# A change to a kernel

A Trainium2 kernel in Tile for eight cores. Each change is traced through the code before it is run; then its result is given, and at the end why.

## The inputs

From the reference program:

~~~python
kernel_name = 'mk_vit_tower_d1_tok_img768_r4_17e925'
~~~

The reference program's inputs, by name, type and shape, before any split over the cores:

~~~text
x: bfloat16 [64, 224, 224, 3]
L0_tok_W: bfloat16 [3840, 192]
L0_tok_b: bfloat16 [192]
L0_attn_w_attn: bfloat16 [192, 576]
L0_attn_b_attn: bfloat16 [576]
L0_attn_w_proj: bfloat16 [192, 192]
L0_attn_b_proj: bfloat16 [192]
L0_attn_rel_emb: bfloat16 [511, 16]
L0_ffn_Wqk: bfloat16 [192, 384]
L0_ffn_bqk: bfloat16 [384]
L0_ffn_Wv: bfloat16 [3, 192, 64]
L0_ffn_bv: bfloat16 [3, 64]
L0_ffn_conv_w: bfloat16 [64, 1, 3]
L0_ffn_conv_b: bfloat16 [64]
L0_ffn_glob: bfloat16 [4, 64]
L0_ffn_pos_bias: bfloat16 [64, 64]
L0_ffn_Wg1: bfloat16 [192, 32]
L0_ffn_bg1: bfloat16 [32]
L0_ffn_Wg2: bfloat16 [32, 3]
L0_ffn_bg2: bfloat16 [3]
L0_ffn_Wp: bfloat16 [192, 192]
L0_ffn_bp: bfloat16 [192]
~~~

## The kernel

This version passes the check below. Parts that the changes do not touch are left out, as marked.

~~~python
from concourse import mybir
BF = mybir.dt.bfloat16
F32 = mybir.dt.float32
FR = mybir.dt.float32r
AF = mybir.ActivationFunctionType
OP = mybir.AluOpType
AX = mybir.AxisListType
def input_shard_spec():
    return {"x": (("core_a", "core_b", "hbm"), None, None, None)}
def kernel(tc, ins, outs):
    nc = tc.nc
    V, S, G, PE = nc.vector, nc.scalar, nc.gpsimd, nc.tensor
    x, out = ins["x"], outs[0]
    NP = 4
    with (
        tc.sbuf_pool(name="cst", bufs=1) as cst,
        tc.sbuf_pool(name="big", bufs=1) as big,
        tc.sbuf_pool(name="wk", bufs=2) as wk,
        tc.sbuf_pool(name="st2", bufs=1) as st2,
        tc.psum_pool(name="psS", bufs=1) as psS,
        tc.psum_pool(name="psY", bufs=1) as psY,
        tc.psum_pool(name="psF", bufs=2) as psF,
        tc.psum_pool(name="psP", bufs=1) as psP,
    ):
        cur = [None]
        turn = [0]
        def mmt(shape=(128, 512), dt=F32):
            turn[0] += 1
            pool = cur[0] or (psF, psF, psP)[turn[0] % 3]
            return pool.tile(list(shape), dt, name="mm", tag="mm")
        st_cm = tc.sbuf_pool(name="st", bufs=1)
        st = st_cm.__enter__()
        Wt = st.tile([128, 2, 5, 576], BF, name="Wt")
        xs = [[st.tile([112, 8, 336], BF, name=f"xs{h}{q}") for q in range(2)] for h in range(2)]
# ... lines 35 to 42 left out
        def load192(name, src, cols, eng):
            r1 = cst.tile([128, cols], BF, name=name + "_r1")
            r2 = cst.tile([128, cols], BF, name=name + "_r2")
            eng.dma_start(out=r1[:], in_=src[0:128, :])
            eng.dma_start(out=r2[0:64, :], in_=src[128:192, :])
            eng.dma_start(out=r2[64:128, :], in_=src[128:192, :])
            return r1, r2
        rows = cst.tile([16, 192], BF, name="rows")
        G.memset(rows[:], 0.0)
        rel = cst.tile([98, 2, 16], BF, name="rel")
        G.memset(rel[:], 0.0)
        ident = cst.tile([128, 128], BF, name="ident")
        G.memset(ident[:], 1.0)
        G.affine_select(out=ident[:], in_=ident[:], pattern=[[1, 128]], compare_op=OP.is_equal, fill=0.0, base=0, channel_multiplier=-1)
# ... lines 57 to 69 left out
        wv1 = cst.tile([128, 3, 64], BF, name="wv_r1")
        wv2 = cst.tile([128, 3, 64], BF, name="wv_r2")
# ... lines 72 to 77 left out
        def loadb(name, src, n):
            t = cst.tile([98, n], BF, name=name)
            nc.sync.dma_start(out=t[:], in_=src.broadcast_to([98, n]))
            return t
# ... lines 82 to 86 left out
        msk = cst.tile([128, 4], F32, name="msk")
        for i, (d, e) in enumerate(((16, 0), (16, 1), (8, 0), (8, 1))):
            V.tensor_reduce(out=msk[:, i:i + 1], in_=ident[:].rearrange("p (a e d) -> p a e d", e=2, d=d)[:, :, e, :], axis=AX.XY, op=OP.add)
        ones = cst.tile([128, 128], BF, name="ones")
        V.memset(ones[:], 1.0)
        onesA = cst.tile([128, 128], BF, name="onesA")
        V.memset(onesA[:], 0.0)
        V.memset(onesA[0:64, :], 1.0)
        onesAB = cst.tile([128, 2], BF, name="onesAB")
# ... lines 96 to 98 left out
        nhalf = cst.tile([98, 4], F32, name="nhalf")
        V.memset(nhalf[:], -0.5)
        zer = cst.tile([128, 192], BF, name="zer")
        V.memset(zer[:], 0.0)
        I1 = cst.tile([128, 192], FR, name="I1")
        I2A = cst.tile([128, 192], FR, name="I2A")
        I2B = cst.tile([128, 192], FR, name="I2B")
# ... lines 106 to 108 left out
        V.tensor_copy(I2A[0:64, 128:192], ident[0:64, 0:64])
        V.tensor_copy(I2B[64:128, 128:192], ident[64:128, 64:128])
        xT = st2.tile([128, 6, 8, 14, 14], BF, name="xT")
        xr = [st.tile([112, 14, 384], BF, name=f"xr{h}") for h in range(2)]
        n = 0
        for h in range(2):
            for q in range(2):
                rv = xr[h][:, 7 * q:7 * q + 7].rearrange("p g (i e) -> p g i e", i=8)
# ... lines 117 to 124 left out
                for c in range(3):
                    tp = mmt((128, 7, 112), BF)
                    for g in range(7):
                        PE.transpose(tp[:, g, :], xr[h][:, 7 * q + g].rearrange("p (u c) -> p c u", c=3)[:, c], ident[0:112, 0:112])
                    dst = xT[:, h * 3 + c, :, 7 * q:7 * q + 7, :]
                    src = tp[:].rearrange("p g (b i) -> p b g i", b=8)
                    if n % 2 == 0:
                        V.tensor_copy(dst, src)
# ... lines 133 to 135 left out
        wM = [[st2.tile([128, 576], BF, name=f"wM{h}{i}") for i in range(2)] for h in range(2)]
        wL = [st.tile([128, 2, 576], BF, name=f"wL{h}") for h in range(2)]
        wR = [st.tile([128, 2, 576], BF, name=f"wR{h}") for h in range(2)]
        for h in range(2):
            w = [Wt[:, h, s] for s in range(5)]
            s12 = st.tile([128, 576], F32, name=f"s12_{h}")
            s34 = st.tile([128, 576], F32, name=f"s34_{h}")
            V.tensor_add(s12[:], w[1], w[2])
            G.tensor_add(s34[:], w[3], w[4])
            V.tensor_add(s12[:], s12[:], w[0])
            V.tensor_add(s12[:], s12[:], s34[:])
# ... lines 147 to 150 left out
        pb = mmt()
# ... lines 152 to 154 left out
        bc = cst.tile([128, 32], F32, name="bc")
        V.tensor_copy(bc[:], pb[:, 0:32])
        def bcol(i, t):
            return bc[:, 16 * t + i:16 * t + i + 1]
        bqm = cst.tile([128, 2, 2], F32, name="bqm")
        for t in range(2):
            for e in range(2):
                V.tensor_mul(bqm[:, t, e:e + 1], bcol(0, t), msk[:, e:e + 1])
        def lost_sets():
            for h in range(2):
                er = 0 if h == 0 else 13
                rest = slice(1, 14) if h == 0 else slice(0, 13)
                allr = slice(0, 14)
                lost = (2, 4) if h == 0 else (1, 3)
                sets = [(h, Wt[:, h, s], allr) for s in lost]
                for i, s in enumerate((3, 4)):
                    sets.append((2, wL[h][:, i], rest if s in lost else allr))
                for i, s in enumerate((1, 2)):
                    sets.append((3, wR[h][:, i], rest if s in lost else allr))
                for c in range(3):
                    for i, (sd, w_, rr) in enumerate(sets):
                        xk = xT[:, 3 * h + c]
                        z = xk[:, :, rr, er] if sd < 2 else xk[:, :, 0 if sd == 2 else 13, rr]
                        yield sd, w_[:, 192 * c:192 * c + 192], rr, z, h == 0 and c == 0 and i == 0, h == 1 and c == 2 and i == 5
        Cs1 = cst.tile([128, 4, 8, 14], F32, name="Cs1")
        Cs2 = cst.tile([128, 4, 4, 14], F32, name="Cs2")
# ... lines 181 to 193 left out
        hT = [big.tile([128, 588], FR, name=f"h_{p}") for p in range(NP)]
        def embed(p):
            h_ = hT[p]
            mats = [(k, i, wM[k // 3][i][:, 192 * (k % 3):192 * (k % 3) + 192]) for k in range(6) for i in range(2)]
            I_ = mmt()
            for n_, (k, i, w_) in enumerate(mats):
                PE.matmul(I_[:, 0:392], lhsT=w_[:, 0:128], rhs=xT[:, k, 2 * p:2 * p + 2], start=n_ == 0, stop=n_ == 11)
            V.tensor_scalar(out=h_[:, 0:392].rearrange("p (b i j) -> p b i j", b=2, i=14), in0=I_[:, 0:392].rearrange("p (b j i) -> p b i j", b=2, i=14), scalar1=bcol(6, 0), scalar2=None, op0=OP.add)
            yield
            J_ = mmt()
            for n_, (k, i, w_) in enumerate(mats):
                for ab in range(2):
                    PE.matmul(J_[64 * ab:64 * ab + 64, 0:196], lhsT=w_[:, 128:192], rhs=xT[:, k, 2 * p + ab], start=n_ == 0, stop=n_ == 11)
            S.activation(out=h_[:, 392:588].rearrange("p (i j) -> p i j", i=14), in_=J_[:, 0:196].rearrange("p (j i) -> p i j", i=14), func=AF.Identity, bias=bcol(6, 1))
            if p == 0:
                yield
            hv1 = h_[:, 0:392].rearrange("p (b i j) -> p b i j", b=2, i=14)
            hv2 = h_[:, 392:588].rearrange("p (i j) -> p i j", i=14)
            for s in range(4):
                for hv, cs in ((hv1, Cs1[:, s, 2 * p:2 * p + 2]), (hv2, Cs2[:, s, p])):
                    a = hv[..., 13 * s, :] if s < 2 else hv[..., 13 * (s - 2)]
                    (V if p == 0 and hv is hv1 else G).tensor_sub(a, a, cs)
            yield
# ... lines 217 to 221 left out
        def make(name, r1, r2, cols, center):
            k1 = cst.tile([128, cols], BF, name=name + "_k1") if center else r1
            kA = cst.tile([128, cols], BF, name=name + "_kA")
            kB = cst.tile([128, cols], BF, name=name + "_kB")
            G.memset(kA[64:128, :], 0.0)
            G.memset(kB[0:64, :], 0.0)
            if not center:
                G.tensor_copy(kA[0:64, :], r2[0:64])
                G.tensor_copy(kB[64:128, :], r2[64:128])
                return k1, kA, kB
            for c0 in range(0, cols, 288):
                c1 = min(cols, c0 + 288)
                w = c1 - c0
                pm = mmt()
                PE.matmul(pm[:, 0:w], lhsT=ones[:], rhs=r1[:, c0:c1], start=True, stop=False)
                PE.matmul(pm[:, 0:w], lhsT=onesA[:], rhs=r2[:, c0:c1], start=False, stop=True)
                V.scalar_tensor_tensor(out=k1[:, c0:c1], in0=pm[:, 0:w], scalar=-1.0 / 192, in1=r1[:, c0:c1], op0=OP.mult, op1=OP.add)
                V.scalar_tensor_tensor(out=kA[0:64, c0:c1], in0=pm[0:64, 0:w], scalar=-1.0 / 192, in1=r2[0:64, c0:c1], op0=OP.mult, op1=OP.add)
                V.scalar_tensor_tensor(out=kB[64:128, c0:c1], in0=pm[64:128, 0:w], scalar=-1.0 / 192, in1=r2[64:128, c0:c1], op0=OP.mult, op1=OP.add)
            return k1, kA, kB
        def second(name, W, c0):
            k1, kA, kB = W
            t = cst.tile([128, 3, 128], BF, name=name + "_P")
            cs = slice(c0 + 128, c0 + 192)
            G.memset(t[:], 0.0)
            G.tensor_copy(t[:, 0, 0:64], k1[:, cs])
            G.tensor_copy(t[:, 1, 64:128], k1[:, cs])
            G.tensor_copy(t[0:64, 2, 0:64], kA[0:64, cs])
            G.tensor_copy(t[64:128, 2, 64:128], kB[64:128, cs])
            return t
        Watt = make("watt", watt1[:], watt2[:], 576, True)
        Pq, Pk = second("aq", Watt, 0), second("ak", Watt, 192)
        rel8 = cst.tile([98, 2, 8, 16], BF, name="rel8")
# ... lines 255 to 259 left out
        relT = cst.tile([128, 2, 196], F32, name="relT")
        for t in range(2):
            V.tensor_scalar(out=relT[:, t], in0=pr[:, 0:196], scalar1=bcol(1, t), scalar2=None, op0=OP.add)
        vaug = [cst.tile([98, 2, 12, 17], BF, name=f"vaug{i}") for i in range(4)]
        vaf = [cst.tile([98, 2, 3, 65], BF, name=f"vaf{i}") for i in range(4)]
# ... lines 265 to 268 left out
        ra = cst.tile([98, 8, 24], F32, name="ra")
        rf = cst.tile([98, 8, 6], F32, name="rf")
        def lin(W, P, c0, r1, r2, p1, p2, mid=None):
            k1, kA, kB = W
            PE.matmul(p1, lhsT=k1[:, c0:c0 + 128], rhs=r1, start=True, stop=False)
            if mid is not None:
                mid()
            PE.matmul(p1[:, 0], lhsT=kA[:, c0:c0 + 128], rhs=r2, start=False, stop=False)
            PE.matmul(p1[:, 1], lhsT=kB[:, c0:c0 + 128], rhs=r2, start=False, stop=True)
            PE.matmul(p2, lhsT=P[:, 0], rhs=r1[:, 0], start=True, stop=False)
            PE.matmul(p2, lhsT=P[:, 1], rhs=r1[:, 1], start=False, stop=False)
            PE.matmul(p2, lhsT=P[:, 2], rhs=r2, start=False, stop=True)
        def v1v(t):
            return t[:, 0:392].rearrange("p (b t) -> p b t", b=2)
        def square(h, name):
            sqc[0] += 1
            sq = sql[sqc[0] % len(sql)]
            S.activation(out=sq[:, 0:588], in_=h[:], func=AF.Square)
            return sq
        sql = [cst.tile([128, 618], BF, name=f"sq{i}") for i in range(3)]
        sqc = [0]
        hbl = [cst.tile([128, 618], BF, name=f"hb{i}") for i in range(2)]
        for t in sql + hbl:
            G.memset(t[:, 588:618], 0.0)
        def token_sums(o, src, w, wAB, n):
            for f in range(2):
                for b in range(2):
                    PE.matmul(o[:, 2 * f + b], lhsT=src[:, 196 * b + 98 * f:196 * b + 98 * f + n], rhs=w, start=True, stop=False)
                    PE.matmul(o[:, 2 * f + b], lhsT=src[:, 392 + 98 * f:392 + 98 * f + n], rhs=wAB[:, b], start=False, stop=True)
        def rstd_of(s1, s2):
            m = wk.tile([98, 4], F32, name="lm")
            e = wk.tile([98, 4], F32, name="le")
            r = wk.tile([98, 4], F32, name="lr")
            rb = wk.tile([98, 4, 64], BF, name="lrb")
            V.tensor_scalar(out=m[:], in0=s1, scalar1=1.0 / 192, scalar2=None, op0=OP.mult)
            V.tensor_scalar(out=e[:], in0=s2, scalar1=1.0 / 192, scalar2=1e-5, op0=OP.mult, op1=OP.add)
            V.tensor_mul(m[:], m[:], m[:])
            V.tensor_sub(e[:], e[:], m[:])
            G.tensor_tensor(out=r[:], in0=e[:], in1=nhalf[:], op=OP.pow)
            V.tensor_copy(rb[:], r[:].rearrange("p (t o) -> p t o", o=1).broadcast_to([98, 4, 64]))
            return r, rb
        def normalise(h, rb, name):
            p1, p2 = mmt(), mmt()
            for f in range(2):
                for b in range(2):
                    PE.matmul(p1[:, 196 * b + 98 * f:196 * b + 98 * f + 98], lhsT=rb[:, 2 * f + b, 0:1].broadcast_to([98, 128]), rhs=ident[0:98, 0:98], start=True, stop=True)
                PE.matmul(p2[:, 98 * f:98 * f + 98], lhsT=rb[:, 2 * f:2 * f + 2].rearrange("p a b -> p (a b)"), rhs=ident[0:98, 0:98], start=True, stop=True)
            n = wk.tile([128, 588], BF, name=name)
            V.tensor_mul(n[:, 0:392], h[:, 0:392], p1[:, 0:392])
            V.tensor_mul(n[:, 392:588], h[:, 392:588], p2[:, 0:196])
            return n[:, 0:392].rearrange("p (b t) -> p b t", b=2), n[:, 392:588]
        ptl = [[cst.tile([98, 2, 324], BF, name=f"pt{i}_{k}") for i in range(n)] for k, n in enumerate((5, 3))]
        ptc = [0, 0]
        for t in ptl[0] + ptl[1]:
            G.memset(t[:, :, 294:324], 0.0)
        def scores(units, scale, kind=0):
            s = psS.tile([98, 4, 512], F32, name="s")
            for r, (k, q) in enumerate(units):
                PE.matmul(s[:, r, 0:196], lhsT=k[:, 0:98], rhs=q, start=True, stop=True)
            for r, (k, q) in enumerate(units):
                PE.matmul(s[:, r, 196:294], lhsT=k[:, 98:196], rhs=q[:, 98:196], start=True, stop=True)
            pts = []
            for r in range(0, len(units), 2):
                ptc[kind] += 1
                pt = ptl[kind][ptc[kind] % len(ptl[kind])]
                S.activation(out=pt[:, :, 0:294], in_=s[:, r:r + 2, 0:294], func=AF.Exp, scale=scale)
                d = pt[:, :, 0:294].rearrange("p r (z t) -> p r z t", z=3)[:, :, 0:3:2]
                G.affine_select(out=d, in_=d, pattern=[[0, 2], [0, 2], [1, 98]], compare_op=OP.is_ge, fill=0.0, base=0, channel_multiplier=-1)
                pts += [pt[:, 0], pt[:, 1]]
            return pts
        def pv(yd, i, pt, va):
            PE.matmul(yd[:, 0, i], lhsT=pt[:, 0:128], rhs=va[:, 0, i], start=True, stop=True)
            PE.matmul(yd[:, 1, i], lhsT=pt[:, 98:226], rhs=va[:, 0, i], start=True, stop=False)
            PE.matmul(yd[:, 1, i], lhsT=pt[:, 196:324], rhs=va[:, 1, i], start=False, stop=True)
        def to_features(tk, name):
            tp = mmt((128, 588), BF)
            for i in range(3):
                for f in range(2):
                    PE.transpose(tp[:, 196 * i + 98 * f:196 * i + 98 * f + 98], tk[:, f, 128 * i:128 * i + 128], ident[0:98, 0:98])
            y = wk.tile([128, 588], BF, name=name)
            S.copy(y[:], tp[:])
            return y[:, 0:392].rearrange("p (b t) -> p b t", b=2), y[:, 392:588]
        def scale_tokens(tk, b, ydh, rr, d):
            nh = 192 // d
            yv = ydh.rearrange("p (f h) d -> p f h d", f=2)
            rv = rr.rearrange("p (f h o) -> p f h o", f=2, o=1)
            for h0, h1, o in ((0, 128 // d, 128 * b), (128 // d, nh, 256 + 64 * b)):
                V.tensor_mul(
                    tk[:, :, o:o + (h1 - h0) * d].rearrange("p f (h d) -> p f h d", d=d),
                    yv[:, :, h0:h1, 0:d],
                    rv[:, :, h0:h1].broadcast_to([98, 2, h1 - h0, d]),
                )
        st_a = {}
        def pre(p):
            h = hT[p]
            sq = square(h, "sq")
            ps = mmt()
            s1 = ps[:, 0:4].rearrange("p (t o) -> p t o", o=1)
            s2 = ps[:, 8:12].rearrange("p (t o) -> p t o", o=1)
            hb = hbl[p % 2]
            G.tensor_copy(hb[:, 0:588], h[:])
            token_sums(s1, hb, ones[:, 0:1], onesAB[:].rearrange("p (a o) -> p a o", o=1), 128)
            token_sums(s2, sq, ones[:, 0:1], onesAB[:].rearrange("p (a o) -> p a o", o=1), 128)
            r, rb = rstd_of(s1[0:98, :, 0], s2[0:98, :, 0])
            yield
            n1, n2 = normalise(h, rb, "n")
            yield
            pq1, pq2 = mmt(), mmt()
            lin(Watt, Pq, 0, n1, n2, v1v(pq1), pq2[:, 0:196])
            Q = []
            for e in range(2):
                a = wk.tile([128, 2, 196], BF, name=f"qa{e}")
                b = wk.tile([128, 196], BF, name=f"qb{e}")
                V.tensor_scalar(out=a[:].rearrange("p b t -> p (b t)"), in0=pq1[:, 0:392], scalar1=bcol(0, 0), scalar2=msk[:, e:e + 1], op0=OP.add, op1=OP.mult)
                S.activation(out=b[:], in_=pq2[:, 0:196], func=AF.Identity, bias=bqm[:, 1, e:e + 1], scale=msk[:, e:e + 1])
                Q.append((a, b))
            yield
            pk1, pk2 = mmt(), mmt()
            lin(Watt, Pk, 192, n1, n2, v1v(pk1), pk2[:, 0:196])
            k1 = wk.tile([128, 2, 196], BF, name="k1")
            k2 = wk.tile([128, 196], BF, name="k2")
            V.tensor_add(k1[:], v1v(pk1), relT[:, 0:1].broadcast_to([128, 2, 196]))
            V.tensor_add(k2[:], pk2[:, 0:196], relT[:, 1])
            yield
            for b in range(2):
                pvv = mmt()
                for hf in range(2):
                    o = pvv[0:98, 192 * hf:192 * hf + 192]
                    ts = slice(98 * hf, 98 * hf + 98)
                    PE.matmul(o, lhsT=n1[:, b, ts], rhs=Watt[0][:, 384:576], start=True, stop=False)
                    PE.matmul(o, lhsT=n2[:, ts], rhs=Watt[1 + b][:, 384:576], start=False, stop=True)
                va = vaug[2 * (p % 2) + b]
                S.copy(va[:].rearrange("p f h d -> p (f h) d")[:, :, 0:16], pvv[0:98, 0:384].rearrange("p (g d) -> p g d", d=16))
                yield
            st_a[p] = (Q, k1, k2)
        st_g = {}
        def attention1(p):
            h = hT[p]
            Q, k1, k2 = st_a[p]
            tk = wk.tile([98, 2, 384], BF, name="yt")
            for b in range(2):
                va = vaug[2 * (p % 2) + b]
                ydt = psY.tile([128, 512], F32, name="ydt")
                yd = ydt[:, 0:408].rearrange("p (f h d) -> p f h d", f=2, h=12)
                jobs = [[(e, j, 2 * j + e, True) for j in range(4)] for e in range(2)]
                jobs.append([(e, 2 * b + i, 8 + 2 * i + e, False) for e in range(2) for i in range(2)])
                for job in jobs:
                    units = []
                    for e, j, hd, t1 in job:
                        rs = slice(32 * j, 32 * j + 32)
                        units.append((k1[rs, b], Q[e][0][rs, b]) if t1 else (k2[rs], Q[e][1][rs]))
                    for (e, j, hd, t1), pt in zip(job, scores(units, 0.25)):
                        pv(yd, hd, pt, va)
                    yield
                rr = ra[:, 2 * p + b]
                ydh = ydt[0:98, 0:408].rearrange("p (g d) -> p g d", d=17)
                V.reciprocal(rr, ydh[:, :, 16])
                scale_tokens(tk, b, ydh, rr, 16)
                yield
            st_y[p] = tk
        st_y = {}
        def project(p):
            h = hT[p]
            y1, y2 = to_features(st_y[p], "yT")
            pr1, pr2 = mmt(), mmt()
            lin(Wpr, Ppr, 0, y1, y2, v1v(pr1), pr2[:, 0:196])
            g = wk.tile([128, 588], FR, name="g")
            V.scalar_tensor_tensor(out=g[:, 0:392], in0=pr1[:, 0:392], scalar=bpj[:, 0:1], in1=h[:, 0:392], op0=OP.add, op1=OP.add)
            V.scalar_tensor_tensor(out=g[:, 392:588], in0=pr2[:, 0:196], scalar=bpj[:, 1:2], in1=h[:, 392:588], op0=OP.add, op1=OP.add)
            st_g[p] = g
            yield
        def gate(a):
            V.tensor_add(a[:], a[:], bg1v)
            pz = wk.tile([98, 4, 3, 32], F32, name="gp")
            for t in range(4):
                V.scalar_tensor_tensor(out=pz[:, t], in0=a[:, t:t + 1, :].broadcast_to([98, 3, 32]), scalar=0.0, in1=wg2v[:, t], op0=OP.max, op1=OP.mult)
            L = wk.tile([98, 4, 3], F32, name="L")
            V.tensor_reduce(out=L[:].rearrange("p t e -> p (t e)"), in_=pz[:].rearrange("p t e j -> p (t e) j"), axis=AX.X, op=OP.add)
            V.tensor_add(L[:], L[:], bg2v)
            m = wk.tile([98, 4], F32, name="gm")
            mb = lambda z: z[:].rearrange("p (t o) -> p t o", o=1).broadcast_to([98, 4, 3])
            def softmax(dst, src, keep=None):
                V.tensor_reduce(out=m[:], in_=src[:], axis=AX.X, op=OP.max)
                V.tensor_sub(dst[:], src[:], mb(m))
                S.activation(out=dst[:], in_=dst[:], func=AF.Exp)
                if keep is not None:
                    V.tensor_mul(dst[:], dst[:], keep[:])
                V.tensor_reduce(out=m[:], in_=dst[:], axis=AX.X, op=OP.add)
                V.reciprocal(m[:], m[:])
                V.tensor_mul(dst[:], dst[:], mb(m))
            g = wk.tile([98, 4, 3], F32, name="gg")
            softmax(g, L)
            c = wk.tile([98, 4, 3], F32, name="gc")
            V.tensor_tensor(out=c[:, :, 0:2], in0=g[:, :, 1:3], in1=g[:, :, 0:1].broadcast_to([98, 4, 2]), op=OP.is_le)
            V.tensor_tensor(out=c[:, :, 2:3], in0=g[:, :, 2:3], in1=g[:, :, 1:2], op=OP.is_le)
            nn = wk.tile([98, 4, 3], F32, name="gn")
            V.tensor_scalar(out=nn[:], in0=c[:], scalar1=-1.0, scalar2=1.0, op0=OP.mult, op1=OP.add)
            kp = wk.tile([98, 4, 3], F32, name="gk")
# ... lines 467 to 469 left out
            w = wk.tile([98, 4, 3], F32, name="gw")
            softmax(w, g, kp)
            return w
        def ffn(p, cc):
# ... lines 474 to 482 left out
            ga = wk.tile([98, 4, 32], F32, name="ga")
# ... lines 484 to 486 left out
            yield
            pq1, pq2 = mmt(), mmt()
            v = v1v(pq1)
            def taps():
                for i, (k1_, kA, kB) in enumerate(Wtap):
                    so, si = (slice(1, 196), slice(0, 195)) if i == 0 else (slice(0, 195), slice(1, 196))
                    PE.matmul(v[:, :, so], lhsT=k1_[:], rhs=n1[:, :, si], start=False, stop=False, skip_group_check=True)
                    PE.matmul(v[:, 0, so], lhsT=kA[:], rhs=n2[:, si], start=False, stop=False, skip_group_check=True)
                    PE.matmul(v[:, 1, so], lhsT=kB[:], rhs=n2[:, si], start=False, stop=False, skip_group_check=True)
            lin(Wqk, Pfq, 0, n1, n2, v, pq2[:, 0:196], mid=taps)
            q1 = wk.tile([128, 2, 196], BF, name="fq1")
            q2 = wk.tile([128, 196], BF, name="fq2")
            V.tensor_scalar(out=q1[:].rearrange("p b t -> p (b t)"), in0=pq1[:, 0:392], scalar1=bq2[:, 0:1], scalar2=None, op0=OP.add)
            V.tensor_scalar(out=q1[0:64, :, 0], in0=q1[0:64, :, 0], scalar1=edge[:, 0:1], scalar2=None, op0=OP.subtract)
            V.tensor_scalar(out=q1[0:64, :, 195], in0=q1[0:64, :, 195], scalar1=edge[:, 1:2], scalar2=None, op0=OP.subtract)
            S.activation(out=q2[:], in_=pq2[:, 0:196], func=AF.Identity, bias=bq2[:, 1:2])
            yield
            pk1, pk2 = mmt(), mmt()
            lin(Wqk, Pfk, 192, n1, n2, v1v(pk1), pk2[:, 0:196])
            k1 = wk.tile([128, 2, 196], BF, name="fk1")
            k2 = wk.tile([128, 196], BF, name="fk2")
            V.tensor_scalar(out=k1[:].rearrange("p b t -> p (b t)"), in0=pk1[:, 0:392], scalar1=bcol(5, 0), scalar2=None, op0=OP.add)
            S.activation(out=k2[:], in_=pk2[:, 0:196], func=AF.Identity, bias=bcol(5, 1))
# ... lines 510 to 526 left out
            tk = wk.tile([98, 2, 384], BF, name="ct")
            pt1 = scores([(k1[64 * r:64 * r + 64, b], q1[64 * r:64 * r + 64, b]) for b in range(2) for r in range(2)], 0.125, 1)
            pt2 = scores([(k2[64 * r:64 * r + 64], q2[64 * r:64 * r + 64]) for r in range(2)], 0.125, 1)
            yield
            for b in range(2):
                ydt = mmt()
                yd = ydt[:, 0:390].rearrange("p (f e d) -> p f e d", f=2, e=3)
                for e in range(2):
                    pv(yd, e, pt1[2 * b + e], vv[b])
                pv(yd, 2, pt2[b], vv[b])
# ... lines 537 to 540 left out
                wr = wk.tile([98, 6], F32, name=f"wr{b}")
# ... lines 542 to 546 left out
            ob = big.tile([98, 2, 384], BF, name=f"ob{p}")
# ... lines 548 to 562 left out
            yield
        def weave(*gens):
            live = [[g, n, 0, pool] for g, n, pool in gens]
            while live:
                e = min(live, key=lambda e: (e[2] + 0.5) / e[1])
                cur[0] = e[3]
                try:
                    next(e[0])
                    e[2] += 1
                except StopIteration:
                    live.remove(e)
                cur[0] = None
        def drain(g):
            for _ in g:
                pass
# ... lines 578 to 580 left out
        bvb = cst.tile([128, 2], BF, name="bvb")
# ... lines 582 to 590 left out
        bpj = cst.tile([128, 2], F32, name="bpj")
# ... lines 592 to 594 left out
        def ffn_weights():
            nonlocal Wqk, Wv, Wp, Wg, WgAB, Pfq, Pfk, Wtap, edge, bq2
            Wqk = make("wqk", wqk1[:], wqk2[:], 384, True)
            Pfq, Pfk = second("fq", Wqk, 0), second("fk", Wqk, 192)
            yield
            pm = mmt()
            PE.matmul(pm[:, 0:32], lhsT=ones[:], rhs=wg1[:], start=True, stop=False)
            PE.matmul(pm[:, 0:32], lhsT=onesA[:], rhs=wg2_[:], start=False, stop=True)
            Wg = cst.tile([128, 34], FR, name="Wg")
            WgAB = cst.tile([128, 2, 34], FR, name="WgAB")
            V.tensor_copy(Wg[:, 32:34], ones[:, 0:2])
            V.tensor_copy(WgAB[:].rearrange("p a b -> p (a b)"), zer[:, 0:68])
            V.tensor_copy(WgAB[0:64, 0, 32:34], ones[0:64, 0:2])
            V.tensor_copy(WgAB[64:128, 1, 32:34], ones[64:128, 0:2])
            V.scalar_tensor_tensor(out=Wg[:, 0:32], in0=pm[:, 0:32], scalar=-1.0 / 192, in1=wg1[:], op0=OP.mult, op1=OP.add)
            V.scalar_tensor_tensor(out=WgAB[0:64, 0, 0:32], in0=pm[0:64, 0:32], scalar=-1.0 / 192, in1=wg2_[0:64], op0=OP.mult, op1=OP.add)
            V.scalar_tensor_tensor(out=WgAB[64:128, 1, 0:32], in0=pm[64:128, 0:32], scalar=-1.0 / 192, in1=wg2_[64:128], op0=OP.mult, op1=OP.add)
            yield
            cw = cst.tile([128, 3, 64], F32, name="cw")
            pcw = mmt()
            cwr = cst.tile([16, 3, 128], BF, name="cwr")
            for j in range(3):
                V.tensor_copy(cwr[:, j, :], ident[0:16, 10 + j:11 + j].broadcast_to([16, 128]))
                PE.matmul(pcw[:, 64 * j:64 * j + 64], lhsT=cwr[:, j, :], rhs=rows[:, 0:64], start=True, stop=True)
            V.tensor_copy(cw[:].rearrange("p a b -> p (a b)"), pcw[:, 0:192])
            yield
            Wtap = []
            for j in (0, 2):
                ks = []
                for i, k in enumerate(Wqk):
                    t = cst.tile([128, 128], BF, name=f"tap{j}_{i}")
                    G.memset(t[:, 64:128], 0.0)
                    G.tensor_mul(t[:, 0:64], k[:, 0:64], cw[:, j, :])
                    ks.append(t)
                Wtap.append(ks)
            for k in Wqk:
                G.tensor_mul(k[:, 0:64], k[:, 0:64], cw[:, 1, :])
            yield
            edge = cst.tile([64, 2], F32, name="edge")
            V.tensor_mul(edge[:, 0:1], bc[0:64, 4:5], bc[0:64, 10:11])
            V.tensor_mul(edge[:, 1:2], bc[0:64, 4:5], bc[0:64, 12:13])
            bq2 = cst.tile([128, 2], F32, name="bq2")
            V.tensor_copy(bq2[:, 0:1], bcol(4, 0))
            V.tensor_copy(bq2[:, 1:2], bcol(4, 1))
            V.tensor_mul(bq2[0:64, 0:1], bq2[0:64, 0:1], bc[0:64, 11:12])
            V.tensor_add(bq2[0:64, 0:1], bq2[0:64, 0:1], edge[:, 0:1])
            V.tensor_add(bq2[0:64, 0:1], bq2[0:64, 0:1], edge[:, 1:2])
            V.tensor_add(bq2[0:64, 0:1], bq2[0:64, 0:1], bc[0:64, 8:9])
            Wv = make("wv", wv1[:].rearrange("p e d -> p (e d)"), wv2[:].rearrange("p e d -> p (e d)"), 192, True)
            yield
            Wp = make("wp", wp1[:], wp2[:], 192, False)
            yield
        Wqk = Wv = Wp = Wg = WgAB = Pfq = Pfk = Wtap = edge = bq2 = None
        bg2v = bg2r[:].rearrange("p (o e) -> p o e", o=1).broadcast_to([98, 4, 3])
        bg1v = bg1r[:].rearrange("p (o e) -> p o e", o=1).broadcast_to([98, 4, 32])
        wg2v = wg2r[:].rearrange("p (o j e) -> p o e j", o=1, e=3).broadcast_to([98, 4, 3, 32])
        bvf = bvr[:].rearrange("p (e d) -> p e d", e=3)
        bpf = bpr[:].rearrange("p (o e) -> p o e", o=1).broadcast_to([98, 2, 192])
        st_cm.__exit__(None, None, None)
        rc_cm = tc.sbuf_pool(name="rc", bufs=1, reuse_waits="tile")
        rc = rc_cm.__enter__()
        recv = [rc.tile([98, 8, 768], BF, name=f"recv{i}") for i in range(NP)]
        o_ = out.rearrange("(r j b) (p h) d -> j b p r (h d)", r=8, j=NP, h=2)
        with tc.collective(replica_groups=[list(range(8))], shared_outs=[r[:] for r in recv], sems=NP) as cc:
            weave((attention1(0), 8, psF), (ffn_weights(), 6, psF), (pre(1), 6, psP), (embed(2), 2, psP))
            weave((attention1(1), 8, psF), (ffn(0, cc), 17, psF), (pre(2), 6, psP), (embed(3), 2, psP))
            weave((attention1(2), 8, psF), (ffn(1, cc), 17, psF), (pre(3), 6, psP))
            weave((attention1(3), 8, psF), (ffn(2, cc), 17, psF))
# ... lines 663 to 665 left out
~~~

## The check

Each version is built for the chip and then run in the instruction-level simulator with its race detector on. The run must end, and the outputs must be finite and agree with the reference within bounds. A version can fail by a data race, a semaphore race, a deadlock, NaN or inf, wrong values, a read of memory that it has not written, or a refusal by the build. The simulator fills memory that was never written with NaN and refuses most reads of bytes that still belong to an earlier tile. Tile gives a tile its slot at its first write; tiles of one tag take their slots in the order in which the code first writes them, while other ready work may be reordered; a deadlock over slots is found when the kernel is built.

## Change 1, to the kernel above

~~~diff
--- before.py
+++ after.py
@@ -17,16 +17,16 @@
         tc.sbuf_pool(name="big", bufs=1) as big,
         tc.sbuf_pool(name="wk", bufs=2) as wk,
         tc.sbuf_pool(name="st2", bufs=1) as st2,
-        tc.psum_pool(name="psS", bufs=1) as psS,
+        tc.psum_pool(name="psS", bufs=3) as psS,
         tc.psum_pool(name="psY", bufs=1) as psY,
         tc.psum_pool(name="psF", bufs=2) as psF,
-        tc.psum_pool(name="psP", bufs=1) as psP,
+        tc.psum_pool(name="psP", bufs=2) as psP,
     ):
         cur = [None]
         turn = [0]
         def mmt(shape=(128, 512), dt=F32):
             turn[0] += 1
-            pool = cur[0] or (psF, psF, psP)[turn[0] % 3]
+            pool = cur[0] or (psF, psP)[turn[0] % 2]
             return pool.tile(list(shape), dt, name="mm", tag="mm")
         st_cm = tc.sbuf_pool(name="st", bufs=1)
         st = st_cm.__enter__()
@@ -85,7 +85,9 @@
         bvr = loadb("bvr", ins["L0_ffn_bv"].rearrange("(o e) d -> o (e d)", o=1), 192)
         bpr = loadb("bpr", ins["L0_ffn_bp"].rearrange("(r c) -> r c", r=1), 192)
         msk = cst.tile([128, 4], F32, name="msk")
-        for i, (d, e) in enumerate(((16, 0), (16, 1), (8, 0), (8, 1))):
+        mskh = cst.tile([128, 8], F32, name="mskh")
+        V.tensor_reduce(out=mskh[:], in_=ident[:].rearrange("p (h d) -> p h d", d=16), axis=AX.X, op=OP.add)
+        for i, d, e in ((2, 8, 0), (3, 8, 1)):
             V.tensor_reduce(out=msk[:, i:i + 1], in_=ident[:].rearrange("p (a e d) -> p a e d", e=2, d=d)[:, :, e, :], axis=AX.XY, op=OP.add)
         ones = cst.tile([128, 128], BF, name="ones")
         V.memset(ones[:], 1.0)
@@ -109,11 +111,11 @@
         V.tensor_copy(I2A[0:64, 128:192], ident[0:64, 0:64])
         V.tensor_copy(I2B[64:128, 128:192], ident[64:128, 64:128])
         xT = st2.tile([128, 6, 8, 14, 14], BF, name="xT")
-        xr = [st.tile([112, 14, 384], BF, name=f"xr{h}") for h in range(2)]
         n = 0
         for h in range(2):
             for q in range(2):
-                rv = xr[h][:, 7 * q:7 * q + 7].rearrange("p g (i e) -> p g i e", i=8)
+                xr = st.tile([112, 7, 384], BF, name="xr", bufs=2)
+                rv = xr[:].rearrange("p g (i e) -> p g i e", i=8)
                 sv = xs[h][q][:].rearrange("p i (g e) -> p g i e", g=7)
                 if q == 0:
                     V.tensor_copy(rv, sv)
@@ -125,7 +127,7 @@
                 for c in range(3):
                     tp = mmt((128, 7, 112), BF)
                     for g in range(7):
-                        PE.transpose(tp[:, g, :], xr[h][:, 7 * q + g].rearrange("p (u c) -> p c u", c=3)[:, c], ident[0:112, 0:112])
+                        PE.transpose(tp[:, g, :], xr[:, g].rearrange("p (u c) -> p c u", c=3)[:, c], ident[0:112, 0:112])
                     dst = xT[:, h * 3 + c, :, 7 * q:7 * q + 7, :]
                     src = tp[:].rearrange("p g (b i) -> p b g i", b=8)
                     if n % 2 == 0:
@@ -138,8 +140,8 @@
         wR = [st.tile([128, 2, 576], BF, name=f"wR{h}") for h in range(2)]
         for h in range(2):
             w = [Wt[:, h, s] for s in range(5)]
-            s12 = st.tile([128, 576], F32, name=f"s12_{h}")
-            s34 = st.tile([128, 576], F32, name=f"s34_{h}")
+            s12 = st.tile([128, 576], F32, name="s12", bufs=1)
+            s34 = st.tile([128, 576], F32, name="s34", bufs=1)
             V.tensor_add(s12[:], w[1], w[2])
             G.tensor_add(s34[:], w[3], w[4])
             V.tensor_add(s12[:], s12[:], w[0])
@@ -156,10 +158,6 @@
         V.tensor_copy(bc[:], pb[:, 0:32])
         def bcol(i, t):
             return bc[:, 16 * t + i:16 * t + i + 1]
-        bqm = cst.tile([128, 2, 2], F32, name="bqm")
-        for t in range(2):
-            for e in range(2):
-                V.tensor_mul(bqm[:, t, e:e + 1], bcol(0, t), msk[:, e:e + 1])
         def lost_sets():
             for h in range(2):
                 er = 0 if h == 0 else 13
@@ -268,11 +266,9 @@
             G.memset(t[:, :, :, 64], 1.0)
         ra = cst.tile([98, 8, 24], F32, name="ra")
         rf = cst.tile([98, 8, 6], F32, name="rf")
-        def lin(W, P, c0, r1, r2, p1, p2, mid=None):
+        def lin(W, P, c0, r1, r2, p1, p2):
             k1, kA, kB = W
             PE.matmul(p1, lhsT=k1[:, c0:c0 + 128], rhs=r1, start=True, stop=False)
-            if mid is not None:
-                mid()
             PE.matmul(p1[:, 0], lhsT=kA[:, c0:c0 + 128], rhs=r2, start=False, stop=False)
             PE.matmul(p1[:, 1], lhsT=kB[:, c0:c0 + 128], rhs=r2, start=False, stop=True)
             PE.matmul(p2, lhsT=P[:, 0], rhs=r1[:, 0], start=True, stop=False)
@@ -317,29 +313,37 @@
             V.tensor_mul(n[:, 0:392], h[:, 0:392], p1[:, 0:392])
             V.tensor_mul(n[:, 392:588], h[:, 392:588], p2[:, 0:196])
             return n[:, 0:392].rearrange("p (b t) -> p b t", b=2), n[:, 392:588]
-        ptl = [[cst.tile([98, 2, 324], BF, name=f"pt{i}_{k}") for i in range(n)] for k, n in enumerate((5, 3))]
+        ptl = [[cst.tile([98, 422], BF, name=f"pt{i}_{k}") for i in range(n)] for k, n in enumerate((7, 5))]
         ptc = [0, 0]
+        kal = [cst.tile([128, 618], BF, name=f"ka{i}") for i in range(2)]
+        fkl = [cst.tile([128, 618], BF, name=f"fk{i}") for i in range(2)]
         for t in ptl[0] + ptl[1]:
-            G.memset(t[:, :, 294:324], 0.0)
-        def scores(units, scale, kind=0):
-            s = psS.tile([98, 4, 512], F32, name="s")
-            for r, (k, q) in enumerate(units):
-                PE.matmul(s[:, r, 0:196], lhsT=k[:, 0:98], rhs=q, start=True, stop=True)
-            for r, (k, q) in enumerate(units):
-                PE.matmul(s[:, r, 196:294], lhsT=k[:, 98:196], rhs=q[:, 98:196], start=True, stop=True)
-            pts = []
-            for r in range(0, len(units), 2):
-                ptc[kind] += 1
-                pt = ptl[kind][ptc[kind] % len(ptl[kind])]
-                S.activation(out=pt[:, :, 0:294], in_=s[:, r:r + 2, 0:294], func=AF.Exp, scale=scale)
-                d = pt[:, :, 0:294].rearrange("p r (z t) -> p r z t", z=3)[:, :, 0:3:2]
-                G.affine_select(out=d, in_=d, pattern=[[0, 2], [0, 2], [1, 98]], compare_op=OP.is_ge, fill=0.0, base=0, channel_multiplier=-1)
-                pts += [pt[:, 0], pt[:, 1]]
-            return pts
-        def pv(yd, i, pt, va):
-            PE.matmul(yd[:, 0, i], lhsT=pt[:, 0:128], rhs=va[:, 0, i], start=True, stop=True)
-            PE.matmul(yd[:, 1, i], lhsT=pt[:, 98:226], rhs=va[:, 0, i], start=True, stop=False)
-            PE.matmul(yd[:, 1, i], lhsT=pt[:, 196:324], rhs=va[:, 1, i], start=False, stop=True)
+            G.memset(t[:, 392:422], 0.0)
+        for t in kal + fkl:
+            G.memset(t[:, 588:618], 0.0)
+        qfl = [cst.tile([128, 6, 196], BF, name=f"qf{i}") for i in range(2)]
+        for t in qfl:
+            G.memset(t[0:64, 2:4], 0.0)
+            G.memset(t[0:64, 5], 0.0)
+            G.memset(t[64:128, 0:2], 0.0)
+            G.memset(t[64:128, 4], 0.0)
+        def probs(mms, diag, n, scale, kind=0):
+            s = psS.tile([128, 512], F32, name="s")
+            for c0, k, q in mms:
+                w = 1
+                for z in q.shape[1:]:
+                    w *= z
+                PE.matmul(s[:, c0:c0 + w], lhsT=k, rhs=q, start=True, stop=True)
+            ptc[kind] += 1
+            pt = ptl[kind][ptc[kind] % len(ptl[kind])]
+            S.activation(out=pt[:, 0:n], in_=s[0:98, 0:n], func=AF.Exp, scale=scale)
+            d = pt[:, 0:n].rearrange("p (z t) -> p z t", t=98)[:, 0::diag]
+            G.affine_select(out=d, in_=d, pattern=[[0, n // 98 // diag], [1, 98]], compare_op=OP.is_ge, fill=0.0, base=0, channel_multiplier=-1)
+            return pt
+        def pv(yd, i, pa, ca, pb, cb, va):
+            PE.matmul(yd[:, 0, i], lhsT=pa[:, ca:ca + 128], rhs=va[:, 0, i], start=True, stop=True)
+            PE.matmul(yd[:, 1, i], lhsT=pa[:, ca + 98:ca + 226], rhs=va[:, 0, i], start=True, stop=False)
+            PE.matmul(yd[:, 1, i], lhsT=pb[:, cb:cb + 128], rhs=va[:, 1, i], start=False, stop=True)
         def to_features(tk, name):
             tp = mmt((128, 588), BF)
             for i in range(3):
@@ -375,20 +379,21 @@
             yield
             pq1, pq2 = mmt(), mmt()
             lin(Watt, Pq, 0, n1, n2, v1v(pq1), pq2[:, 0:196])
-            Q = []
-            for e in range(2):
-                a = wk.tile([128, 2, 196], BF, name=f"qa{e}")
-                b = wk.tile([128, 196], BF, name=f"qb{e}")
-                V.tensor_scalar(out=a[:].rearrange("p b t -> p (b t)"), in0=pq1[:, 0:392], scalar1=bcol(0, 0), scalar2=msk[:, e:e + 1], op0=OP.add, op1=OP.mult)
-                S.activation(out=b[:], in_=pq2[:, 0:196], func=AF.Identity, bias=bqm[:, 1, e:e + 1], scale=msk[:, e:e + 1])
-                Q.append((a, b))
+            qs = wk.tile([128, 588], BF, name="qs")
+            V.tensor_scalar(out=qs[:, 0:392], in0=pq1[:, 0:392], scalar1=bcol(0, 0), scalar2=None, op0=OP.add)
+            S.activation(out=qs[:, 392:588], in_=pq2[:, 0:196], func=AF.Identity, bias=bcol(0, 1))
+            Q1 = wk.tile([128, 8, 2, 196], BF, name="Q1")
+            Q2 = wk.tile([128, 8, 196], BF, name="Q2")
+            for i in range(8):
+                V.tensor_scalar(out=Q1[:, i].rearrange("p b t -> p (b t)"), in0=qs[:, 0:392], scalar1=mskh[:, i:i + 1], scalar2=None, op0=OP.mult)
+            for i in range(8):
+                V.tensor_scalar(out=Q2[:, i], in0=qs[:, 392:588], scalar1=mskh[:, i:i + 1], scalar2=None, op0=OP.mult)
             yield
             pk1, pk2 = mmt(), mmt()
             lin(Watt, Pk, 192, n1, n2, v1v(pk1), pk2[:, 0:196])
-            k1 = wk.tile([128, 2, 196], BF, name="k1")
-            k2 = wk.tile([128, 196], BF, name="k2")
-            V.tensor_add(k1[:], v1v(pk1), relT[:, 0:1].broadcast_to([128, 2, 196]))
-            V.tensor_add(k2[:], pk2[:, 0:196], relT[:, 1])
+            k = kal[p % 2]
+            V.tensor_add(k[:, 0:392].rearrange("p (b t) -> p b t", b=2), v1v(pk1), relT[:, 0:1].broadcast_to([128, 2, 196]))
+            V.tensor_add(k[:, 392:588], pk2[:, 0:196], relT[:, 1])
             yield
             for b in range(2):
                 pvv = mmt()
@@ -400,25 +405,23 @@
                 va = vaug[2 * (p % 2) + b]
                 S.copy(va[:].rearrange("p f h d -> p (f h) d")[:, :, 0:16], pvv[0:98, 0:384].rearrange("p (g d) -> p g d", d=16))
                 yield
-            st_a[p] = (Q, k1, k2)
+            st_a[p] = (Q1, Q2, k)
         st_g = {}
         def attention1(p):
             h = hT[p]
-            Q, k1, k2 = st_a[p]
+            Q1, Q2, k = st_a[p]
             tk = wk.tile([98, 2, 384], BF, name="yt")
             for b in range(2):
                 va = vaug[2 * (p % 2) + b]
                 ydt = psY.tile([128, 512], F32, name="ydt")
                 yd = ydt[:, 0:408].rearrange("p (f h d) -> p f h d", f=2, h=12)
-                jobs = [[(e, j, 2 * j + e, True) for j in range(4)] for e in range(2)]
-                jobs.append([(e, 2 * b + i, 8 + 2 * i + e, False) for e in range(2) for i in range(2)])
-                for job in jobs:
-                    units = []
-                    for e, j, hd, t1 in job:
-                        rs = slice(32 * j, 32 * j + 32)
-                        units.append((k1[rs, b], Q[e][0][rs, b]) if t1 else (k2[rs], Q[e][1][rs]))
-                    for (e, j, hd, t1), pt in zip(job, scores(units, 0.25)):
-                        pv(yd, hd, pt, va)
+                for g in range(3):
+                    Q = Q1[:, 4 * g:4 * g + 4, b] if g < 2 else Q2[:, 4 * b:4 * b + 4]
+                    o = 196 * b if g < 2 else 392
+                    pa = [probs([(0, k[:, o:o + 128], Q[:, 2 * i:2 * i + 2])], 2, 392, 0.25) for i in range(2)]
+                    pb = probs([(0, k[:, o + 98:o + 226], Q[:, :, 98:196])], 1, 392, 0.25)
+                    for i in range(4):
+                        pv(yd, 4 * g + i, pa[i // 2], 196 * (i % 2), pb, 98 * i, va)
                     yield
                 rr = ra[:, 2 * p + b]
                 ydh = ydt[0:98, 0:408].rearrange("p (g d) -> p g d", d=17)
@@ -486,27 +489,25 @@
             n1, n2 = normalise(g, rb, "nf")
             yield
             pq1, pq2 = mmt(), mmt()
-            v = v1v(pq1)
-            def taps():
-                for i, (k1_, kA, kB) in enumerate(Wtap):
-                    so, si = (slice(1, 196), slice(0, 195)) if i == 0 else (slice(0, 195), slice(1, 196))
-                    PE.matmul(v[:, :, so], lhsT=k1_[:], rhs=n1[:, :, si], start=False, stop=False, skip_group_check=True)
-                    PE.matmul(v[:, 0, so], lhsT=kA[:], rhs=n2[:, si], start=False, stop=False, skip_group_check=True)
-                    PE.matmul(v[:, 1, so], lhsT=kB[:], rhs=n2[:, si], start=False, stop=False, skip_group_check=True)
-            lin(Wqk, Pfq, 0, n1, n2, v, pq2[:, 0:196], mid=taps)
-            q1 = wk.tile([128, 2, 196], BF, name="fq1")
-            q2 = wk.tile([128, 196], BF, name="fq2")
-            V.tensor_scalar(out=q1[:].rearrange("p b t -> p (b t)"), in0=pq1[:, 0:392], scalar1=bq2[:, 0:1], scalar2=None, op0=OP.add)
-            V.tensor_scalar(out=q1[0:64, :, 0], in0=q1[0:64, :, 0], scalar1=edge[:, 0:1], scalar2=None, op0=OP.subtract)
-            V.tensor_scalar(out=q1[0:64, :, 195], in0=q1[0:64, :, 195], scalar1=edge[:, 1:2], scalar2=None, op0=OP.subtract)
-            S.activation(out=q2[:], in_=pq2[:, 0:196], func=AF.Identity, bias=bq2[:, 1:2])
+            lin(Wqk, Pfq, 0, n1, n2, v1v(pq1), pq2[:, 0:196])
+            qf = qfl[p % 2]
+            qr = wk.tile([64, 2, 196], BF, name="qr")
+            V.tensor_scalar(out=qr[:].rearrange("p b t -> p (b t)"), in0=pq1[0:64, 0:392], scalar1=bc[0:64, 4:5], scalar2=None, op0=OP.add)
+            V.tensor_scalar(out=qf[64:128, 2:4].rearrange("p b t -> p (b t)"), in0=pq1[64:128, 0:392], scalar1=bc[64:128, 4:5], scalar2=None, op0=OP.add)
+            S.activation(out=qf[0:64, 4], in_=pq2[0:64, 0:196], func=AF.Identity, bias=bc[0:64, 20:21])
+            S.activation(out=qf[64:128, 5], in_=pq2[64:128, 0:196], func=AF.Identity, bias=bc[64:128, 20:21])
+            q0 = wk.tile([64, 2, 196], F32, name="q0")
+            ctap = lambda j: bc[0:64, 10 + j:11 + j]
+            V.tensor_scalar(out=q0[:], in0=qr[:], scalar1=ctap(1), scalar2=bc[0:64, 8:9], op0=OP.mult, op1=OP.add)
+            V.scalar_tensor_tensor(out=q0[:, :, 1:196], in0=qr[:, :, 0:195], scalar=ctap(0), in1=q0[:, :, 1:196], op0=OP.mult, op1=OP.add)
+            V.scalar_tensor_tensor(out=qf[0:64, 0:2, 0:195], in0=qr[:, :, 1:196], scalar=ctap(2), in1=q0[:, :, 0:195], op0=OP.mult, op1=OP.add)
+            V.tensor_copy(qf[0:64, 0:2, 195], q0[:, :, 195])
             yield
             pk1, pk2 = mmt(), mmt()
             lin(Wqk, Pfk, 192, n1, n2, v1v(pk1), pk2[:, 0:196])
-            k1 = wk.tile([128, 2, 196], BF, name="fk1")
-            k2 = wk.tile([128, 196], BF, name="fk2")
-            V.tensor_scalar(out=k1[:].rearrange("p b t -> p (b t)"), in0=pk1[:, 0:392], scalar1=bcol(5, 0), scalar2=None, op0=OP.add)
-            S.activation(out=k2[:], in_=pk2[:, 0:196], func=AF.Identity, bias=bcol(5, 1))
+            k = fkl[p % 2]
+            V.tensor_scalar(out=k[:, 0:392], in0=pk1[:, 0:392], scalar1=bcol(5, 0), scalar2=None, op0=OP.add)
+            S.activation(out=k[:, 392:588], in_=pk2[:, 0:196], func=AF.Identity, bias=bcol(5, 1))
             yield
             vv = []
             for b in range(2):
@@ -525,15 +526,19 @@
             wev = we[:].rearrange("p (f b) e -> p f b e", b=2)
             yield
             tk = wk.tile([98, 2, 384], BF, name="ct")
-            pt1 = scores([(k1[64 * r:64 * r + 64, b], q1[64 * r:64 * r + 64, b]) for b in range(2) for r in range(2)], 0.125, 1)
-            pt2 = scores([(k2[64 * r:64 * r + 64], q2[64 * r:64 * r + 64]) for r in range(2)], 0.125, 1)
+            q01 = qf[:, 0:4].rearrange("p (e b) t -> p e b t", b=2)
+            pa = [probs([(0, k[:, 196 * b:196 * b + 128], q01[:, :, b])], 2, 392, 0.125, 1) for b in range(2)]
+            pb = probs([(196 * b, k[:, 196 * b + 98:196 * b + 226], q01[:, :, b, 98:196]) for b in range(2)], 1, 392, 0.125, 1)
+            yield
+            pa2 = probs([(0, k[:, 392:520], qf[:, 4:6])], 2, 392, 0.125, 1)
+            pb2 = probs([(0, k[:, 490:618], qf[:, 4:6, 98:196])], 1, 196, 0.125, 1)
             yield
             for b in range(2):
                 ydt = mmt()
                 yd = ydt[:, 0:390].rearrange("p (f e d) -> p f e d", f=2, e=3)
                 for e in range(2):
-                    pv(yd, e, pt1[2 * b + e], vv[b])
-                pv(yd, 2, pt2[b], vv[b])
+                    pv(yd, e, pa[b], 196 * e, pb, 196 * b + 98 * e, vv[b])
+                pv(yd, 2, pa2, 196 * b, pb2, 98 * b, vv[b])
                 yield
                 rr = rf[:, 2 * p + b]
                 ydh = ydt[0:98, 0:390].rearrange("p (g d) -> p g d", d=65)
@@ -593,7 +598,7 @@
         V.tensor_add(bpj[:, 1:2], pbq[:, 0:1], bcol(3, 1))
         drain(embed(1))
         def ffn_weights():
-            nonlocal Wqk, Wv, Wp, Wg, WgAB, Pfq, Pfk, Wtap, edge, bq2
+            nonlocal Wqk, Wv, Wp, Wg, WgAB, Pfq, Pfk
             Wqk = make("wqk", wqk1[:], wqk2[:], 384, True)
             Pfq, Pfk = second("fq", Wqk, 0), second("fk", Wqk, 192)
             yield
@@ -610,41 +615,11 @@
             V.scalar_tensor_tensor(out=WgAB[0:64, 0, 0:32], in0=pm[0:64, 0:32], scalar=-1.0 / 192, in1=wg2_[0:64], op0=OP.mult, op1=OP.add)
             V.scalar_tensor_tensor(out=WgAB[64:128, 1, 0:32], in0=pm[64:128, 0:32], scalar=-1.0 / 192, in1=wg2_[64:128], op0=OP.mult, op1=OP.add)
             yield
-            cw = cst.tile([128, 3, 64], F32, name="cw")
-            pcw = mmt()
-            cwr = cst.tile([16, 3, 128], BF, name="cwr")
-            for j in range(3):
-                V.tensor_copy(cwr[:, j, :], ident[0:16, 10 + j:11 + j].broadcast_to([16, 128]))
-                PE.matmul(pcw[:, 64 * j:64 * j + 64], lhsT=cwr[:, j, :], rhs=rows[:, 0:64], start=True, stop=True)
-            V.tensor_copy(cw[:].rearrange("p a b -> p (a b)"), pcw[:, 0:192])
-            yield
-            Wtap = []
-            for j in (0, 2):
-                ks = []
-                for i, k in enumerate(Wqk):
-                    t = cst.tile([128, 128], BF, name=f"tap{j}_{i}")
-                    G.memset(t[:, 64:128], 0.0)
-                    G.tensor_mul(t[:, 0:64], k[:, 0:64], cw[:, j, :])
-                    ks.append(t)
-                Wtap.append(ks)
-            for k in Wqk:
-                G.tensor_mul(k[:, 0:64], k[:, 0:64], cw[:, 1, :])
-            yield
-            edge = cst.tile([64, 2], F32, name="edge")
-            V.tensor_mul(edge[:, 0:1], bc[0:64, 4:5], bc[0:64, 10:11])
-            V.tensor_mul(edge[:, 1:2], bc[0:64, 4:5], bc[0:64, 12:13])
-            bq2 = cst.tile([128, 2], F32, name="bq2")
-            V.tensor_copy(bq2[:, 0:1], bcol(4, 0))
-            V.tensor_copy(bq2[:, 1:2], bcol(4, 1))
-            V.tensor_mul(bq2[0:64, 0:1], bq2[0:64, 0:1], bc[0:64, 11:12])
-            V.tensor_add(bq2[0:64, 0:1], bq2[0:64, 0:1], edge[:, 0:1])
-            V.tensor_add(bq2[0:64, 0:1], bq2[0:64, 0:1], edge[:, 1:2])
-            V.tensor_add(bq2[0:64, 0:1], bq2[0:64, 0:1], bc[0:64, 8:9])
             Wv = make("wv", wv1[:].rearrange("p e d -> p (e d)"), wv2[:].rearrange("p e d -> p (e d)"), 192, True)
             yield
             Wp = make("wp", wp1[:], wp2[:], 192, False)
             yield
-        Wqk = Wv = Wp = Wg = WgAB = Pfq = Pfk = Wtap = edge = bq2 = None
+        Wqk = Wv = Wp = Wg = WgAB = Pfq = Pfk = None
         bg2v = bg2r[:].rearrange("p (o e) -> p o e", o=1).broadcast_to([98, 4, 3])
         bg1v = bg1r[:].rearrange("p (o e) -> p o e", o=1).broadcast_to([98, 4, 32])
         wg2v = wg2r[:].rearrange("p (o j e) -> p o e j", o=1, e=3).broadcast_to([98, 4, 3, 32])
@@ -656,7 +631,7 @@
         recv = [rc.tile([98, 8, 768], BF, name=f"recv{i}") for i in range(NP)]
         o_ = out.rearrange("(r j b) (p h) d -> j b p r (h d)", r=8, j=NP, h=2)
         with tc.collective(replica_groups=[list(range(8))], shared_outs=[r[:] for r in recv], sems=NP) as cc:
-            weave((attention1(0), 8, psF), (ffn_weights(), 6, psF), (pre(1), 6, psP), (embed(2), 2, psP))
+            weave((attention1(0), 8, psF), (ffn_weights(), 4, psF), (pre(1), 6, psP), (embed(2), 2, psP))
             weave((attention1(1), 8, psF), (ffn(0, cc), 17, psF), (pre(2), 6, psP), (embed(3), 2, psP))
             weave((attention1(2), 8, psF), (ffn(1, cc), 17, psF), (pre(3), 6, psP))
             weave((attention1(3), 8, psF), (ffn(2, cc), 17, psF))
~~~

### Trace

1. Hunks in order.
 - PSUM pools: `psS` goes to 3 slots, `psP` to 2, and `mmt` rotates over two pools.
 - `mskh` [128,8] is added; `msk` columns 0 and 1 are no longer written.
 - `xr` becomes a 7-group tile of 2 slots.
 - `s12` and `s34` become single-slot tags.
 - `bqm` goes, and `lin` loses `mid`.
 - `ptl` becomes [98,422] tiles, rings of 7 and 5. `kal`, `fkl` and `qfl` are added. `probs` replaces `scores`, and `pv` takes two tiles with offsets.
 - `pre` builds `qs`, `Q1`, `Q2` and `k`; `attention1` uses them.
 - `ffn` does the conv on q itself, writes `qf` and `k`, and calls `probs` five times.
 - `ffn_weights` loses taps, `edge` and `bq2`; its weave weight becomes 4.

2. PSUM banks. Before: `psS` [98,4,512] F32 is 8 KiB, 4 banks, plus 1 + 2 + 1 = 8. After: 3 one-bank slots for `s`, plus 1 + 2 + 2 = 8. The count is exactly the eight banks. `mmt` tiles are at most 2048 B (`(128, 7, 112)` BF is 1568 B). It fits.

3. SBUF. `st` printed tiles: `Wt` 11520, `xs` 21504, `xr` 10752 (was 21504), `wL`/`wR` 9216, `s12`/`s34` 4608 (was 9216). `st` falls by about 15 KiB. Outside it, `Q1` adds 12544, `Q2` 6272, `qs` 2352, `kal`/`fkl` 4944, `qfl` 4704, `qr`/`q0` 4704, against removed `qa`, `qb`, `k1`, `k2`, `fq*`, `fk*`, taps and `cw`, for about 20 KiB net. The peak moves by about 5 KiB; a full total cannot be formed with lines left out.

4. `xr` slots. Four tiles over 2 slots: (0,0), (0,1), (1,0), (1,1). Does the third wait on something later? It needs only the transposes of the first, issued earlier in code. No cycle. `s12` for h=1 waits on the readers of h=0, which also come earlier, though the final combining lines are left out.

5. Heads in `pre`. The old unit for head `2 * j + e` used rows 32j..32j+31 with mask e, so rows 16(2j+e). `mskh[:, i]` is 1 on rows 16i..16i+15, the same rows. `Q2[:, 4 * b + i]` keeps rows 64b+16i, which is where features 128..191 of batch b lie. The bias `bcol(0, 1)` is added before the mask, equal to the old `bqm`. Values match.

6. `attention1` reads. For g=0, b=0: `k[:, 0:128]`, `k[:, 98:226]`. For g=2: o=392, `k[:, 392:520]` and `k[:, 490:618]`; columns 588:618 come from `G.memset(t[:, 588:618], 0.0)`. All columns 0:588 are written by the two `tensor_add`s. The rhs is [128,2,196] = 392 or [128,4,98] = 392 columns, under 512. The contraction is over all 128 partitions, with masked rows zero. Legal and initialised.

7. Masks and `pv`, kind 0. `pa`: n=392, diag=2, blocks z=0 and 2 are queries 0..97 of each head, pattern [[0,2],[1,98]]. `pb`: diag=1, four blocks, pattern [[0,4],[1,98]]. `pv` with ca=196 reads up to 422; cb=294 reads 294:422. Columns 0:392 are written by the Exp and 392:422 by the memset. This closes for kind 0, because every kind 0 call has n=392.

8. Conv on q. `qr` = q + bias; `q0` = tap1·qr + bc8; columns 1..195 gain tap0·qr[t-1]; `qf` columns 0..194 gain tap2·qr[t+1]; column 195 is copied. The old `edge` correction removed the bias of the missing neighbour, so the sums agree. `qf` blocks: 0,1 rows 0:64; 2,3 rows 64:128; 4 rows 0:64; 5 rows 64:128. The four memsets in `qfl` fill exactly the other halves. `bc[64:128, 4:5]` and column 20 are `bcol(4, ·)`. Complete.

9. `pb` in `ffn`. Two matmuls write columns 0:196 and 196:392 of one bank, each `start=True, stop=True`. The Trainium skill's PSUM page says that such a start clears bits, not data, so the first result stays. Then n=392, all written.

10. `pb2` in `ffn`. `pb2 = probs([(0, k[:, 490:618], qf[:, 4:6, 98:196])], 1, 196, 0.125, 1)`. The matmul gives w = 2·98 = 196 columns, and the Exp writes `pt[:, 0:196]` only. Its reader is `pv(yd, 2, pa2, 196 * b, pb2, 98 * b, vv[b])`. For b=0, cb=0 reads 0:128, covered. For b=1, cb=98 reads `pb[:, 98:226]`. Who wrote columns 196:226? The setup memset covers 392:422 only. An earlier user of the same ring tile could have done it with an n=392 Exp, so the ring needs counting.

11. Ring of kind 1, five tiles, `ptc[1]` from 0. In `ffn(0)`: `pa` b=0 takes 1, `pa` b=1 takes 2, `pb` takes 3, `pa2` takes 4, `pb2` takes 5, and 5 % 5 = 0. In `ffn(1)`: 6..10, so indices 1, 2, 3, 4, 0. In every `ffn`, `pb2` lands on `ptl[1][0]`, and nothing else does. Columns 196:392 of that tile are therefore never written at any time. The tile sits in `cst`, with one slot and a private tag, so no sibling fills it either.

12. Does the read matter? The third matmul of `pv` takes `lhsT=pb[:, 98:226]`, where columns 98..127 of the stationary operand are the unwritten ones. They lead to output partitions 98..127 of `yd[:, 1, 2]`, while the printed epilogue view is `ydt[0:98, ...]`. So the wanted rows stay finite. Yet the instruction itself reads 30 unwritten columns on 98 partitions, and the result in PSUM is NaN there. Dependency tracking cannot supply missing bytes.

13. Remaining places. `pa2` has n=392, and at 196·b it reads at most 422: covered. The three `psS` slots are released by each Exp, so five successive `probs` calls drain. `Q1` for p=2 takes the slot of p=0 after `attention1(0)`, which is earlier in code. `nonlocal` and the None line match the reduced names. The border, ffn and gate lines left out are not judged.

14. Weighing. No refusal, cycle or race shows in the printed lines. The read in step 10 is certain on every schedule, at the first `ffn(0)` with b=1. It is a read of never-written memory, so the read is the first fault. The forecast is a failure by that uninitialised read, with NaN on the way as the nearest alternative label.

Verdict before the run: it reads memory that it has not written, or goes out of bounds (chance of passing: 6 in 100).

### Result

The version read memory that it had not written, or went out of bounds.

~~~text
concourse.bass_interp.WorkerFailure: Worker process crashed during simulation: 1 (exit code 1), 2 (exit code 1), 3 (exit code 1), 4 (exit code 1), 5 (exit code 1), 6 (exit code 1), 7 (exit code 1), 8 (exit code 1)
Worker 1 raised RuntimeError: Attempt to read data for sbuf tensor pt0_1_605 (id: 94) accessed memory that's partially uninitialized
(The other workers' errors are in this exception's `raised`, and on stderr.)
~~~

## Trying a fix

Steps 10 and 11 found this. The message's `pt0_1` is `ptl[1][0]`, the fifth ring tile, taken only by `pb2`. With n=196 its `pb[:, 98:226]` reads 30 columns that neither the Exp nor the 392:422 memset wrote. The setup memset must reach down to column 196.

~~~diff
--- before.py
+++ after.py
@@ -319,5 +319,5 @@
         fkl = [cst.tile([128, 618], BF, name=f"fk{i}") for i in range(2)]
         for t in ptl[0] + ptl[1]:
-            G.memset(t[:, 392:422], 0.0)
+            G.memset(t[:, 196:422], 0.0)
         for t in kal + fkl:
             G.memset(t[:, 588:618], 0.0)
~~~

The memset now meets the n=196 Exp at column 196, so both `pv` reads of `pb2`, 0:128 and 98:226, find written bytes. In tiles with n=392 the Exp overwrites the zeros, ordered by Tile on the same tile. No space is added. Other padded reads, such as those of `kal` and `fkl`, and the reads of `qfl`, are covered by their own writes. What remains is a fault that the first one hid, such as values out of bounds in the moved conv or in a left-out line. Chance of passing: 90 in 100.

The patched version passed the check.

The run confirms that writing columns 196 to 421 at setup removes the fault: the matmul still reads columns 196 to 225, and now they are written; the patched version was not run on a chip. The patch cures the fault by supplying bytes and gives up no part of the change. The wanted rows, 0 to 97, did not depend on them. One wording is off: `ptl[1][0]`, called the "fifth ring tile", is first in the list and fifth in use. The other printed pads need no mending.

## Why change 1 failed

The deciding rule, no read of memory that was never written, comes from the check, and it holds even for columns whose products nobody uses. Before the change every unit wrote 294 columns and `G.memset(t[:, :, 294:324], 0.0)` the rest. A chip would read stale bytes without effect on the wanted rows (not run), so the repair satisfies the check and changes no wanted value.

The trace in hindsight. The forecast was right, by the real cause. Step 10 found the uncovered columns and step 11 decided it by counting the ring; both hold. Step 12's NaN in PSUM is not run, since the simulator stopped at the read. Steps 3, 13 and 14 left the space total and the unprinted lines open, and step 4 the readers of `s12`; the patched version, which differs only in the memset, settles these for the check.

To carry over. When operands of 128 columns are cut from a packed, rotating tile, compute the last column read at each offset against the smallest width written, and count which ring slots the narrow writer fills before any wider writer has filled them; here no wider writer ever does.
